# A change to a kernel

A Trainium2 kernel in raw Bass. Each change is traced through the code before it is run; then its result is given, and at the end why.

## The kernel

This version passes the check below. Parts that the changes do not touch are left out, as marked.

~~~python
from contextlib import ExitStack
# ... lines 2 to 7 stand in the diff
U8 = mybir.dt.uint8
ALU = mybir.AluOpType
ACT = mybir.ActivationFunctionType
AX = mybir.AxisListType
P = 128
EPS = 1e-5
MASKED = -float(2**104)
TURN = 4
class Stage:
    def __init__(self, eng, name, shift):
        self.eng, self.reg = eng, eng.alloc_register(name)
        eng.reg_mov(self.reg, TURN + shift + 1)
    def number(self, j):
        return j.at + 1 if j.turn is None else self.eng.snap(self.reg)
    def begin(self, j):
        if j.turn is not None:
            self.eng.reg_add(self.reg, self.reg, 1)
class Count:
    def __init__(self, at, turn=None):
        self.at, self.turn = at, turn
    def plus(self, n):
        return Count(self.at + n, self.turn)
    def times(self, factor, more=0):
        if self.turn is None:
            return factor * self.at + more
        return self.turn * (factor * TURN) + (factor * self.at + more)
    def rounds(self, slots):
        if self.turn is None:
            return self.at // slots
        return self.turn * (TURN // slots) + self.at // slots
    def slot(self, slots):
        return self.at % slots
    def at_least(self, n):
        least = self.at if self.turn is None else TURN + self.at
        assert self.turn is None or least >= n
        return least >= n
    def within(self, n):
        return self.turn is not None or 0 <= self.at < n
def run(eng, first, last, body):
    loop_from, loop_to = TURN, last // TURN * TURN - (TURN if last % TURN == 0 else 0)
    loop_to = min(loop_to, (last - 4) // TURN * TURN)
    for n in range(first, loop_from):
        body(Count(n))
    with eng.Fori(1, loop_to // TURN) as turn:
        for at in range(TURN):
            body(Count(at, turn))
    for n in range(loop_to, last):
        body(Count(n))
def build(nc, x, ctx, mask, g_attn, g_ffn, w_gate, w_exp, b_exp, out):
    B, S, D = x.shape
    M = ctx.shape[1]
    E = w_gate.shape[1]
    N = B * S
    KC = D // P
    MC = 3
    MP = M // MC
    SCALE = 1.0 / float(D) ** 0.5
    REGION = 4096
# ... lines 66 to 74 stand in the diff
            return stack.enter_context(nc.sbuf_tensor(name, shape, dt))
        def ps(name):
            return stack.enter_context(nc.psum_tensor(name, [P, 512], F32))
        def sem(name):
            return stack.enter_context(nc.semaphore(name))
        ident = sb("ident", [P, P])
        ones = sb("ones", [P, P])
        ones_bf = sb("ones_bf", [P, P], BF16)
        before = sb("before", [P, P], BF16)
        half = sb("half", [P, 1])
# ... lines 85 to 120 stand in the diff
        mv1 = sb("mv1", [S, 2, 2])
        ve1 = sb("ve1", [S, 2, 2])
        ln1 = sb("ln1", [S, 2, 2])
        st2 = sb("st2", [S, 2, 6])
        mv2 = sb("mv2", [S, 2, 2])
        ve2 = sb("ve2", [S, 2, 2])
        nmax = sb("nmax", [S, 2])
        nbias = sb("nbias", [S, 2])
        psum_row = sb("psum_row", [S, 2])
        rinv = sb("rinv", [S, 2])
        rscale = sb("rscale", [S, 2])
# ... lines 132 to 144 left out
        pay = sb("pay", [S, 4, 4])
        cnt_i = sb("cnt_i", [1, E], I32)
        til_i = sb("til_i", [1, E], I32)
# ... lines 148 to 155 stand in the diff
        t_base = sb("t_base", [1, TILES])
        tile_base = sb("tile_base", [1, TILES], I32)
        tile_expert = sb("tile_expert", [1, TILES], I32)
# ... lines 159 to 168 stand in the diff
        prob_ps = ps("prob_ps")
        xT_ps = ps("xT_ps")
# ... lines 171 to 174 left out
        valid_ps = small_ps[:, 256:256 + B]
        count_ps = small_ps[0:1, 300:300 + E]
# ... lines 177 to 185 stand in the diff
        list_ld = [sem(f"list_ld{i}") for i in range(4)]
# ... lines 187 to 192 stand in the diff
            sem(n) for n in ("st1_ok", "mv1_ok", "ve1_ok", "rs1_ok", "nm1_ok", "xn_ok"))
        xnT_mm, xnT_ok = sem("xnT_mm"), sem("xnT_ok")
        ctxT_mm = sem("ctxT_mm")
        ctxT_act, ctxT_dve = sem("ctxT_act"), sem("ctxT_dve")
        score_mm, max_ok, nbias_ok, pr_ok = sem("score_mm"), sem("max_ok"), sem("nbias_ok"), sem("pr_ok")
        prT_mm, prT_ok, read_mm = sem("prT_mm"), sem("prT_ok"), sem("read_mm")
        rinv_ok, rscale_ok, x2_ok = sem("rinv_ok"), sem("rscale_ok"), sem("x2_ok")
        st2_ok, mv2_ok, ve2_ok, rs2_ok, nm2_ok, xn2_ok, id_ok = (
            sem(n) for n in ("st2_ok", "mv2_ok", "ve2_ok", "rs2_ok", "nm2_ok", "xn2_ok", "id_ok"))
        xn2T_mm, xn2T_ok, lgT_mm, lgT_ok, lg_mm = (
            sem(n) for n in ("xn2T_mm", "xn2T_ok", "lgT_mm", "lgT_ok", "lg_mm"))
        lmax_ok, lsh_ok, lsum_ok, key_ok, kmax_ok, hot_ok = (
            sem(n) for n in ("lmax_ok", "lsh_ok", "lsum_ok", "key_ok", "kmax_ok", "hot_ok"))
# ... lines 206 to 211 stand in the diff
        block = stack.enter_context(nc.Block())
        @block.sync
# ... lines 214 to 246 stand in the diff
            for s in range(4):
                sp.wait_ge(list_st[s], 16 * (B // 4))
            sp.wait_ge(map_ok, 2)
            def tile(t):
                base = sp.value_load(tile_base[0:1, bass.ds(t.times(1), 1)], min_val=0, max_val=LIST - P)
                if t.at_least(4):
                    sp.wait_ge(take_ok, t.times(1, -3))
                sp.dma_start(li[:, bass.ds(t.times(1), 1), :].rearrange("p o c -> p (o c)"), lst[bass.ds(base, P), :]
                             ).then_inc(list_ld[t.slot(4)], 16)
            run(sp, 0, TILES, tile)
            for s in range(4):
                sp.wait_ge(out_st[s], 16 * ((TILES - s + 3) // 4))
        @block.gpsimd
        def _(pool):
            pool.memset(ident[:, :], 0.0).then_inc(const, 1)
            pool.memset(ones_bf[:, :], 1.0).then_inc(const, 1)
# ... lines 263 to 267 left out
            pool.affine_select(out=ident[:, :], in_=ident[:, :], compare_op=ALU.not_equal, fill=1.0, base=0,
                               pattern=[[-1, P]], channel_multiplier=1).then_inc(const, 1)
# ... lines 270 to 281 stand in the diff
                a = j.slot(2)
                if j.at_least(2):
                    pool.wait_ge(xn_ok, j.times(1, -1))
                spread(j, mv1[:, a, :], ve1[:, a, :], ln1[:, a, 0:1], ln1[:, a, 1:2], mv1_ok, ve1_ok, rs1_ok, nm1_ok)
            def name(j):
                b = j.slot(4)
                if j.at_least(4):
                    pool.wait_ge(list_st[b], j.rounds(4) * 16)
# ... lines 290 to 296 stand in the diff
                pool.wait_ge(scale_ok, now)
                filing.begin(j)
# ... lines 299 to 305 stand in the diff
                      allow_small_or_imprecise_dtypes=True).then_inc(const, 1)
            pool.iota(acc_f[:, :], [[REGION, E]], base=0, channel_multiplier=0,
                      allow_small_or_imprecise_dtypes=True).then_inc(const, 1)
            pool.wait_ge(const, 11)
            pool.affine_select(out=acc[:, :], in_=acc_f[:, :], compare_op=ALU.is_ge, fill=0.0, base=-(P - 1),
                               pattern=[[0, E]], channel_multiplier=1).then_inc(acc_ok, 1)
            pool.affine_select(out=upto[:, :, :], in_=ones[0:1, 0:E * E].rearrange("o (f e) -> o f e", e=E),
                               compare_op=ALU.is_ge, fill=0.0, base=0,
                               pattern=[[1, E], [-1, E]], channel_multiplier=0).then_inc(const, 1)
            pool.iota(tile_no[:, :, :], [[1, TILES], [0, E]], base=0, channel_multiplier=0,
# ... lines 316 to 324 stand in the diff
                if i.plus(2).within(B):
# ... lines 326 to 336 stand in the diff
            def gather(t):
                b = t.slot(4)
                now = gathering.number(t)
                if t.at_least(4):
                    pool.wait_ge(y_ok, now - 4)
                pool.wait_ge(take_ok, now)
                gathering.begin(t)
                pool.indirect_dma_start(rows[:, b, :], None, mid,
                                        bass.IndirectOffsetOnAxis(take[:, b:b + 1], 0)).then_inc(row_ld[b], 16)
            def scatter(t):
                b = t.slot(4)
                now = scattering.number(t)
                pool.wait_ge(put_ok, now)
                pool.wait_ge(y_ok, now)
                scattering.begin(t)
                pool.indirect_dma_start(out, bass.IndirectOffsetOnAxis(put[:, b:b + 1], 0), res[:, b, :], None,
                                        bounds_check=N - 1, oob_is_err=False).then_inc(out_st[b], 16)
            def tile(i):
                if i.plus(3).within(TILES):
                    gather(i.plus(3))
                if i.within(TILES):
                    scatter(i)
            run(pool, -3, TILES, tile)
        @block.scalar
        def _(act):
            act.wait_ge(gate_ld, 32)
# ... lines 363 to 377 stand in the diff
                j = i.plus(-1)
                if j.within(B):
                    act.wait_ge(xn2T_mm, j.times(1, 1))
                    if j.at_least(1):
                        act.wait_ge(lgT_mm, j.times(1))
                    act.activation(xn2T[:, :, :].rearrange("p k s -> p (k s)"), xT_ps[:, 0:KC * S], ACT.Copy
                                   ).then_inc(xn2T_ok, 1)
                j = i.plus(2)
                if j.within(B):
                    ctx_part(j, 2)
                    ctx_part(j, 3)
                j = i.plus(1)
# ... lines 390 to 399 stand in the diff
                    act.wait_ge(lgT_mm, j.times(1, 1))
                    if j.at_least(1):
                        act.wait_ge(lg_mm, j.times(1))
                    act.activation(lgT[:, :], lgT_ps, ACT.Copy).then_inc(lgT_ok, 1)
# ... lines 404 to 412 stand in the diff
            dve.tensor_scalar(mask_add[:, :], mask_u8[:, :], -1.0, -MASKED, ALU.add, ALU.mult).then_inc(mask_ok, 1)
            dve.tensor_reduce(any_valid[:, :], mask_u8[:, :], AX.X, ALU.max).then_inc(mask_ok, 1)
            aggregating1 = Stage(dve, "aggregating1", 2)
            aggregating2 = Stage(dve, "aggregating2", -1)
            def stats1(j):
                a = j.slot(2)
                dve.wait_ge(x_ld[j.slot(4)], j.rounds(4) * 16 + 16)
                dve.bn_stats(st1[:, a, :], x_sb[:, j.slot(4), :]).then_inc(st1_ok, 1)
            def aggregate1(j):
                a = j.slot(2)
                now = aggregating1.number(j)
                if j.at_least(2):
                    dve.wait_ge(nm1_ok, j.times(1, -1))
                dve.wait_ge(st1_ok, now)
                aggregating1.begin(j)
                dve.bn_aggr(mv1[:, a, :], st1[:, a, :]).then_inc(mv1_ok, 1)
# ... lines 429 to 459 stand in the diff
                dve.wait_ge(gv_ok, 1)
# ... lines 461 to 475 stand in the diff
                    dve.wait_ge(nm2_ok, j.times(1, -1))
                dve.wait_ge(st2_ok, now)
                aggregating2.begin(j)
                dve.bn_aggr(mv2[:, j.slot(2), :], st2[:, j.slot(2), :]).then_inc(mv2_ok, 1)
            def choose(j, part):
# ... lines 481 to 484 left out
                elif part == 1:
                    dve.wait_ge(lmax_ok, j.times(1, 1))
                    if j.at_least(2):
                        dve.wait_ge(lsum_ok, j.times(1, -1))
                    dve.tensor_scalar(lsh[:, a, :], lg_ps, lmax[:, :], None, ALU.subtract).then_inc(lsh_ok, 1)
# ... lines 490 to 514 left out
            def batch(i):
                read, gated, soon = i.plus(-1), i.plus(-2), i.plus(2)
# ... lines 517 to 533 left out
                if soon.within(B):
                    aggregate1(soon)
# ... lines 536 to 553 stand in the diff
                    apply1(soon)
                j = i.plus(1)
                if j.within(B):
                    a = j.slot(2)
                    dve.wait_ge(score_mm, j.times(1, 1))
                    dve.tensor_reduce(nmax[:, a:a + 1], score_ps[a][0:S, 0:M], AX.X, ALU.max, negate=True
                                      ).then_inc(max_ok, 1)
                    dve.wait_ge(max_ok, j.times(1, 1))
                    if j.at_least(2):
                        dve.wait_ge(pr_ok, j.times(1, -1))
                    dve.tensor_scalar(nbias[:, a:a + 1], nmax[:, a:a + 1], SCALE, None, ALU.mult).then_inc(nbias_ok, 1)
                if i.turn is None and i.at == -1:
# ... lines 566 to 588 left out
            step(dve.tensor_tensor(past_cum[:, :, :], past[:, :, :], cum_all, ALU.mult))
            step(dve.tensor_reduce(t_exp[:, :], past[:, :, :], AX.X, ALU.add))
            step(dve.tensor_reduce(t_start[:, :], past_cum[:, :, :], AX.X, ALU.max))
            step(dve.scalar_tensor_tensor(t_tmp[:, :], t_start[:, :], -float(P), tile_row[:, :], ALU.mult, ALU.add))
            step(dve.scalar_tensor_tensor(t_base[:, :], t_exp[:, :], float(REGION), t_tmp[:, :], ALU.mult, ALU.add))
            dve.tensor_scalar(tile_base[:, :], t_base[:, :], float(E * REGION), None, ALU.min).then_inc(map_ok, 1)
            dve.tensor_scalar(tile_expert[:, :], t_exp[:, :], float(E - 1), None, ALU.min).then_inc(map_ok, 1)
            def take_rows(t):
                dve.wait_ge(list_ld[t.slot(4)], t.rounds(4) * 16 + 16)
                if t.at_least(4):
                    dve.wait_ge(row_ld[t.slot(4)], t.rounds(4) * 16)
                dve.tensor_copy(take[:, t.slot(4):t.slot(4) + 1],
                                li[:, bass.ds(t.times(1), 1), 0:1].rearrange("p o c -> p (o c)")).then_inc(take_ok, 1)
            def tile(i):
                t = i.plus(4)
                if t.within(TILES):
                    take_rows(t)
                t = i.plus(1)
                if t.within(TILES):
# ... lines 608 to 614 stand in the diff
                    if t.at_least(2):
                        dve.wait_ge(rnT_mm, t.times(1, -1))
                    dve.tensor_scalar(rn[:, t.slot(2), :], rows[:, t.slot(4), :],
                                      li[:, bass.ds(t.times(1), 1), 2:3].rearrange("p o c -> p (o c)"),
                                      li[:, bass.ds(t.times(1), 1), 3:4].rearrange("p o c -> p (o c)"),
                                      ALU.mult, ALU.add).then_inc(rn_ok, 1)
                t = i
                if t.within(TILES):
                    b = t.slot(4)
                    if t.at_least(4):
                        dve.wait_ge(out_st[b], t.rounds(4) * 16)
                    dve.tensor_copy(put[:, b:b + 1], li[:, bass.ds(t.times(1), 1), 0:1].rearrange("p o c -> p (o c)")
                                    ).then_inc(put_ok, 1)
                    dve.wait_ge(y_mm, t.times(1, 1))
                    dve.scalar_tensor_tensor(res[:, b, :], y_ps[t.slot(2)][:, :],
                                             li[:, bass.ds(t.times(1), 1), 1:2].rearrange("p o c -> p (o c)"),
                                             rows[:, b, :], ALU.mult, ALU.add).then_inc(y_ok, 1)
            run(dve, -4, TILES, tile)
        @block.tensor
        def _(pe):
            turning_logits = Stage(pe, "turning_logits", -1)
            def ctx_turn(j, k):
                if k == 0:
                    pe.wait_ge(ctx_ld[j.slot(4)], j.rounds(4) * 16 + 16)
                if k == 0 and j.at_least(1):
                    pe.wait_ge(ctxT_act, j.times(3, -1))
                if k == 1 and j.at_least(1):
                    pe.wait_ge(ctxT_act, j.times(3))
                if k == 2:
                    pe.wait_ge(ctxT_act, j.times(3, 1))
                if k == 3:
# ... lines 646 to 666 stand in the diff
                a = j.slot(2)
                pe.wait_ge(xnT_ok, j.times(1, 1))
                pe.wait_ge(ctxT_act, j.times(3, 3))
                pe.wait_ge(ctxT_dve, j.times(1, 1))
# ... lines 671 to 678 stand in the diff
                pe.wait_ge(hot_ok, j.times(1, 1))
                pe.wait_ge(acc_ok, j.times(1, 1))
                pe.matmul(rank_ps, ones_bf[:, 0:S], acc[:, :], start=True, stop=False)
                pe.matmul(rank_ps, before[0:S, 0:S], hot[:, a, :], start=False, stop=True).then_inc(rank_mm, 1)
            def read_out(j, c):
                a = j.slot(2)
                if c == 0:
# ... lines 686 to 692 stand in the diff
            def batch(i):
# ... lines 694 to 712 stand in the diff
                    x2_turn(gated)
# ... lines 714 to 716 left out
                if now.within(B):
                    read_out(now, 1)
                if gated.within(B):
                    pe.wait_ge(xn2T_ok, gated.times(1, 1))
                    if gated.at_least(1):
                        pe.wait_ge(posm_ok, gated.times(1))
                    for k in range(KC):
                        last = pe.matmul(lgT_ps, wg_sb[:, k, :], xn2T[:, k, :], start=(k == 0), stop=(k == KC - 1))
                    last.then_inc(lgT_mm, 1)
                if turned.within(B):
                    x_turn(turned)
                if now.within(B):
                    read_out(now, 2)
                if gated.within(B):
                    pe.wait_ge(lgT_ok, turning_logits.number(gated))
                    turning_logits.begin(gated)
                    pe.transpose(lg_ps, lgT[:, :], ident[0:E, 0:E]).then_inc(lg_mm, 1)
# ... lines 734 to 741 stand in the diff
            pe.wait_ge(wg_ld, 16)
            pe.wait_ge(gv_ok, 1)
            run(pe, 0, B + 2, batch)
# ... lines 745 to 751 stand in the diff
                t = i.plus(1)
                if t.within(TILES):
                    a = t.slot(2)
                    pe.wait_ge(rn_ok, t.times(1, 1))
                    if t.at_least(2):
                        pe.wait_ge(rnT_ok, t.times(1, -1))
                    for k in range(KC):
                        last = pe.transpose(row_ps[a][:, k * P:(k + 1) * P], rn[:, a, k * P:(k + 1) * P], ident[:, :])
                    last.then_inc(rnT_mm, 1)
                t = i
                if t.within(TILES):
                    a = t.slot(2)
                    expert = pe.value_load(tile_expert[0:1, bass.ds(t.times(1), 1)], min_val=0, max_val=E - 1)
                    pe.wait_ge(rnT_ok, t.times(1, 1))
# ... lines 766 to 774 stand in the diff
def kernel(**inputs):
# ... lines 776 to 781 left out
    for name in _INS:
# ... lines 783 to 786 left out
        args.append(nc.dram_tensor(f"in_{name}", a.shape, _mybir.dt.from_np(a.dtype), kind="ExternalInput").ap())
    b, s, d = inputs["x"].shape
    out = nc.dram_tensor("out_rows", (b * s, d), _mybir.dt.float32, kind="ExternalOutput").ap()
# ... lines 790 to 792 left out
~~~

## The check

Each version is built for the chip and then run in the instruction-level simulator with its race detector on. The run must end, and the outputs must be finite and agree with the reference within bounds. A version can fail by a data race, a semaphore race, a deadlock, NaN or inf, wrong values, a read of memory that it has not written, or a refusal by the build. The simulator fills memory that was never written with NaN and refuses most reads of bytes that still belong to an earlier tile.

## Change 1, to the kernel above

~~~diff
--- before.py
+++ after.py
@@ -2,6 +2,7 @@
 import concourse.bass as bass
 from concourse import mybir
 F32 = mybir.dt.float32
+F32R = mybir.dt.float32r
 BF16 = mybir.dt.bfloat16
 I32 = mybir.dt.int32
 U32 = mybir.dt.uint32
@@ -66,9 +67,11 @@
     TILES = (N + E * (P - 1)) // P
     NO_TOKEN = N
     LIST = E * REGION + P
+    FILL = 64
     assert M == MC * MP and MP <= P and REGION >= N + P and B % TURN == 0 and S < P
     x_rows = x.rearrange("b s d -> (b s) d")
     mid = nc.dram_tensor("mid_rows", (N + 1, D), F32, kind="Internal").ap()
+    mask_rows = nc.dram_tensor("mask_rows", (B, M), BF16, kind="Internal").ap()
     lst = nc.dram_tensor("token_list", (LIST, 4), F32, kind="Internal").ap()
     with ExitStack() as stack:
         def sb(name, shape, dt=F32):
@@ -85,36 +88,37 @@
         eps = sb("eps", [P, 1])
         minus = sb("minus", [P, 1])
         token_ids = sb("token_ids", [P, B], I32)
+        b_pick = sb("b_pick", [3 * E, E, P], BF16)
         rev = sb("rev", [P, E])
         upto = sb("upto", [1, E, E])
         tile_no = sb("tile_no", [1, TILES, E])
         tile_row = sb("tile_row", [1, TILES])
-        fill = sb("fill", [P, LIST // P * 4])
-        fill_rows = fill[:, :].rearrange("p (r c) -> p r c", c=4)
-        zero_row = sb("zero_row", [1, D])
-        w_sb = sb("w_sb", [P, E * KC * D])
+        unused = sb("unused", [P, FILL, 4])
+        zeros = sb("zeros", [1, P])
+        w_raw = sb("w_raw", [P, 2, D])
+        w_hi = sb("w_hi", [P, E * KC * D], F32R)
+        w_lo = sb("w_lo", [P, E * KC * D], F32R)
         wg_sb = sb("wg_sb", [P, KC, E])
-        b_raw = sb("b_raw", [E * KC, P])
         b_part = [sb(f"b_part{i}", [E * KC, P], BF16) for i in range(3)]
-        b_rest = [sb(f"b_rest{i}", [E * KC, P]) for i in range(2)]
-        b3 = sb("b3", [3, E * D], BF16)
+        b_rows = sb("b_rows", [3 * E, D], BF16)
         mask_u8 = sb("mask_u8", [B, M], U8)
         mask_add = sb("mask_add", [B, M], BF16)
-        mask_row = sb("mask_row", [1, B * M], BF16)
+        mask_row = sb("mask_row", [1, 4, M], BF16)
         any_valid = sb("any_valid", [B, 1])
         any_diag = sb("any_diag", [B, B])
         gate_in = sb("gate_in", [P, 2])
         gate_th = sb("gate_th", [P, 2])
         gv = sb("gv", [P, B])
         x_sb = sb("x_sb", [S, 4, D])
-        ctx_sb = sb("ctx_sb", [MP, 4, MC, D])
-        xn = sb("xn", [S, 2, D])
-        xnT = sb("xnT", [P, 2, KC, S])
-        ctxT = sb("ctxT", [P, 2, KC, M])
-        pr = sb("pr", [S, 2, M])
-        prT = sb("prT", [MP, 2, MC, S])
-        x2 = sb("x2", [S, 2, D])
-        xn2 = sb("xn2", [S, 2, D])
+        ctx_sb = sb("ctx_sb", [P, 4, MC, D])
+        xn = sb("xn", [S, D])
+        xnT = sb("xnT", [P, KC, S])
+        ctxT = sb("ctxT", [P, KC, M])
+        pr = sb("pr", [S, M])
+        prT = sb("prT", [MP, MC, S])
+        x2 = sb("x2", [S, D])
+        xn2 = sb("xn2", [S, D])
+        b_raw, b_rest = xn2[0:E * KC, 0:P], [xn2[0:E * KC, (i + 1) * P:(i + 2) * P] for i in range(2)]
         xn2T = sb("xn2T", [P, KC, S])
         lgT = sb("lgT", [E, S])
         st1 = sb("st1", [S, 2, 6])
@@ -148,8 +152,8 @@
         til = sb("til", [1, E])
         cum3 = sb("cum3", [1, E, E])
         cum = sb("cum", [1, E])
-        past = sb("past", [1, TILES, E])
-        past_cum = sb("past_cum", [1, TILES, E])
+        past = xn[0:1, 0:TILES * E].rearrange("o (t e) -> o t e", e=E)
+        past_cum = xn2[0:1, 0:TILES * E].rearrange("o (t e) -> o t e", e=E)
         t_start = sb("t_start", [1, TILES])
         t_exp = sb("t_exp", [1, TILES])
         t_tmp = sb("t_tmp", [1, TILES])
@@ -159,10 +163,10 @@
         li = sb("li", [P, TILES, 4])
         take = sb("take", [P, 4], U32)
         put = sb("put", [P, 4], U32)
-        rows = sb("rows", [P, 4, D])
-        res = sb("res", [P, 4, D])
-        rn = sb("rn", [P, 2, D])
-        rnT = sb("rnT", [P, 2, D])
+        rows, res = ctx_sb[:, 0:4, 0, :], ctx_sb[:, 0:4, 1, :]
+        rn = w_raw
+        rnT_hi = sb("rnT_hi", [P, 2, D], F32R)
+        rnT_lo = sb("rnT_lo", [P, 2, D], F32R)
         ctx_ps = [ps("ctx_ps0"), ps("ctx_ps1")]
         score_ps = [ps("score_ps0"), ps("score_ps1")]
         read_ps = ps("read_ps")
@@ -177,9 +181,11 @@
         row_ps = [xT_ps, prob_ps]
         y_ps = score_ps
         gate_ld, wg_ld, b_ld, mask_ld = sem("gate_ld"), sem("wg_ld"), sem("b_ld"), sem("mask_ld")
-        w_ld = sem("w_ld")
+        w_ld = [sem(f"w_ld{i}") for i in range(2)]
+        w_hi_ok, w_lo_ok = sem("w_hi_ok"), sem("w_lo_ok")
         x_ld = [sem(f"x_ld{i}") for i in range(4)]
         ctx_ld = [sem(f"ctx_ld{i}") for i in range(4)]
+        mask_in = [sem(f"mask_in{i}") for i in range(4)]
         fill_st, zero_st, mask_mv, b_mv = sem("fill_st"), sem("zero_st"), sem("mask_mv"), sem("b_mv")
         mid_st = [sem(f"mid_st{i}") for i in range(2)]
         list_st = [sem(f"list_st{i}") for i in range(4)]
@@ -187,6 +193,7 @@
         row_ld = [sem(f"row_ld{i}") for i in range(4)]
         out_st = [sem(f"out_st{i}") for i in range(4)]
         const = sem("const")
+        pick_ok = sem("pick_ok")
         fill_ok, zero_ok, mask_ok, b_ok = sem("fill_ok"), sem("zero_ok"), sem("mask_ok"), sem("b_ok")
         set_dve, any_ok, valid_mm, th_ok, gv_ok = (sem(n) for n in ("set_dve", "any_ok", "valid_mm", "th_ok", "gv_ok"))
         st1_ok, mv1_ok, ve1_ok, rs1_ok, nm1_ok, xn_ok = (
@@ -206,6 +213,7 @@
         linv_ok, scale_ok, rank_mm, acc_ok, posm_ok, posf_ok, pos_ok = (
             sem(n) for n in ("linv_ok", "scale_ok", "rank_mm", "acc_ok", "posm_ok", "posf_ok", "pos_ok"))
         count_mm, map_step, map_ok = sem("count_mm"), sem("map_step"), sem("map_ok")
+        rnT_hi_ok = sem("rnT_hi_ok")
         take_ok, put_ok, rn_ok, rnT_mm, rnT_ok, y_mm, y_ok = (
             sem(n) for n in ("take_ok", "put_ok", "rn_ok", "rnT_mm", "rnT_ok", "y_mm", "y_ok"))
         CONSTS = 14
@@ -214,33 +222,47 @@
         def _(sp):
             def load(j):
                 sp.dma_start(x_sb[:, j.slot(4), :], x_rows[bass.ds(j.times(S), S), :]).then_inc(x_ld[j.slot(4)], 16)
-                sp.dma_start(ctx_sb[:, j.slot(4), :, :],
+                sp.dma_start(ctx_sb[0:MP, j.slot(4), :, :],
                              ctx[bass.ds(j.times(1), 1), :, :].rearrange("o (c p) d -> p (o c) d", c=MC)
                              ).then_inc(ctx_ld[j.slot(4)], 16)
+            def load_mask(j):
+                sp.dma_start(mask_row[:, j.slot(4), :], mask_rows[bass.ds(j.times(1), 1), :]
+                             ).then_inc(mask_in[j.slot(4)], 16)
             sp.dma_start(mask_u8[:, :], mask).then_inc(mask_ld, 16)
             load(Count(0))
             sp.dma_start(gate_in[:, 0:1], g_attn.rearrange("(a b) -> a b", a=1).to_broadcast([P, 1])).then_inc(gate_ld, 16)
             sp.dma_start(gate_in[:, 1:2], g_ffn.rearrange("(a b) -> a b", a=1).to_broadcast([P, 1])).then_inc(gate_ld, 16)
             load(Count(1))
             sp.wait_ge(mask_ok, 2)
-            sp.dma_start(mask_row[:, :].rearrange("o (b m) -> o b m", b=B), mask_add[:, :]).then_inc(mask_mv, 16)
+            sp.dma_start(mask_rows, mask_add[:, :]).then_inc(mask_mv, 16)
+            sp.wait_ge(mask_mv, 16)
+            for j in range(4):
+                load_mask(Count(j))
             sp.dma_start(wg_sb[:, :, :], w_gate.rearrange("(k p) e -> p k e", p=P)).then_inc(wg_ld, 16)
-            sp.dma_start(b_raw[:, :], b_exp.rearrange("e (c f) -> (e c) f", f=P)).then_inc(b_ld, 16)
+            sp.dma_start(b_raw, b_exp.rearrange("e (c f) -> (e c) f", f=P)).then_inc(b_ld, 16)
             load(Count(2))
             load(Count(3))
             sp.wait_ge(fill_ok, 2)
-            sp.dma_start(lst.rearrange("(p r) c -> p (r c)", p=P), fill[:, :]).then_inc(fill_st, 16)
+            sp.dma_start(lst[0:E * REGION, :].rearrange("(p n r) c -> p n (r c)", p=P, r=FILL),
+                         unused[:, :, :].rearrange("p (n r) c -> p n (r c)", n=1).to_broadcast([P, E * REGION // (P * FILL), FILL * 4])
+                         ).then_inc(fill_st, 16)
+            sp.dma_start(lst[E * REGION:LIST, :], unused[:, 0, :]).then_inc(fill_st, 16)
             sp.wait_ge(zero_ok, 1)
-            sp.dma_start(mid[N:N + 1, :], zero_row[:, :]).then_inc(zero_st, 16)
+            sp.dma_start(mid[N:N + 1, :].rearrange("o (k p) -> o k p", p=P),
+                         zeros[:, :].rearrange("o (k p) -> o k p", k=1).to_broadcast([1, KC, P])).then_inc(zero_st, 16)
             for i in range(3):
                 sp.wait_ge(b_ok, (1, 3, 5)[i])
-                sp.dma_start(b3[i:i + 1, :].rearrange("o (a f) -> o a f", f=P), b_part[i][:, :]).then_inc(b_mv, 16)
+                sp.dma_start(b_rows[i * E:(i + 1) * E, :].rearrange("e (k p) -> e k p", p=P), b_part[i][:, :]
+                             ).then_inc(b_mv, 16)
             def batch(i):
-                sp.dma_start(w_sb[:, bass.ds(i.times(D), D)], w_exp[bass.ds(i.times(P), P), :]).then_inc(w_ld, 16)
+                if i.at_least(2):
+                    sp.wait_ge(w_lo_ok, i.times(1, -1))
+                sp.dma_start(w_raw[:, i.slot(2), :], w_exp[bass.ds(i.times(P), P), :]).then_inc(w_ld[i.slot(2)], 16)
                 sp.wait_ge(x2_ok, i.times(1, 1))
-                sp.dma_start(mid[bass.ds(i.times(S), S), :], x2[:, i.slot(2), :]).then_inc(mid_st[i.slot(2)], 16)
+                sp.dma_start(mid[bass.ds(i.times(S), S), :], x2[:, :]).then_inc(mid_st[i.slot(2)], 16)
                 if i.plus(4).within(B):
                     load(i.plus(4))
+                    load_mask(i.plus(4))
             run(sp, 0, B, batch)
             for s in range(2):
                 sp.wait_ge(mid_st[s], 16 * (B // 2))
@@ -270,12 +292,18 @@
             filing = Stage(pool, "filing", -2)
             gathering = Stage(pool, "gathering", 3)
             scattering = Stage(pool, "scattering", 0)
-            def spread(j, mv, ve, rstd, shift, mv_ok, ve_ok, rs_ok, nm_ok):
+            def split(w):
+                pool.tensor_tensor(w_lo[:, bass.ds(w.times(D), D)], w_raw[:, w.slot(2), :],
+                                   w_hi[:, bass.ds(w.times(D), D)].bitcast(F32), ALU.subtract).then_inc(w_lo_ok, 1)
+            def spread(j, mv, ve, rstd, shift, mv_ok, ve_ok, rs_ok, nm_ok, w=None):
                 pool.wait_ge(mv_ok, j.times(1, 1))
                 pool.tensor_tensor(ve[:, 0:1], mv[:, 1:2], eps[0:S, :], ALU.add).then_inc(ve_ok, 1)
                 pool.tensor_tensor(ve[:, 1:2], mv[:, 0:1], minus[0:S, :], ALU.mult).then_inc(ve_ok, 1)
                 pool.wait_ge(ve_ok, j.times(2, 2))
                 pool.tensor_tensor(rstd, ve[:, 0:1], half[0:S, :], ALU.pow).then_inc(rs_ok, 1)
+                if w is not None:
+                    pool.wait_ge(w_ld[w.slot(2)], w.rounds(2) * 16 + 16)
+                    pool.wait_ge(w_hi_ok, w.times(1, 1))
                 pool.wait_ge(rs_ok, j.times(1, 1))
                 pool.tensor_tensor(shift, ve[:, 1:2], rstd, ALU.mult).then_inc(nm_ok, 1)
             def stats1(j):
@@ -290,7 +318,11 @@
                 pool.tensor_copy(pay[:, b, 0:1], token_ids[0:S, bass.ds(j.times(1), 1)]).then_inc(id_ok, 1)
             def stats2(j):
                 a, b = j.slot(2), j.slot(4)
-                spread(j, mv2[:, a, :], ve2[:, a, :], pay[:, b, 2:3], pay[:, b, 3:4], mv2_ok, ve2_ok, rs2_ok, nm2_ok)
+                w = j.plus(-2)
+                spread(j, mv2[:, a, :], ve2[:, a, :], pay[:, b, 2:3], pay[:, b, 3:4], mv2_ok, ve2_ok, rs2_ok, nm2_ok,
+                       w if w.within(B) else None)
+                if w.within(B):
+                    split(w)
             def file(j):
                 now = filing.number(j)
                 pool.wait_ge(pos_ok, now)
@@ -299,7 +331,7 @@
                 pool.indirect_dma_start(lst, bass.IndirectOffsetOnAxis(pos[:, j.slot(4):j.slot(4) + 1], 0),
                                         pay[:, j.slot(4), :], None).then_inc(list_st[j.slot(4)], 16)
             pool.iota(token_ids[:, :], [[S, B]], base=0, channel_multiplier=1).then_inc(const, 1)
-            pool.memset(zero_row[:, :], 0.0).then_inc(zero_ok, 1)
+            pool.memset(zeros[:, :], 0.0).then_inc(zero_ok, 1)
             pool.affine_select(out=before[:, :], in_=ones_bf[:, :], compare_op=ALU.is_gt, fill=0.0, base=0,
                                pattern=[[1, P]], channel_multiplier=-1).then_inc(const, 1)
             pool.iota(rev[:, :], [[-1, E]], base=E, channel_multiplier=0,
@@ -316,9 +348,14 @@
                       allow_small_or_imprecise_dtypes=True).then_inc(const, 1)
             pool.iota(tile_row[:, :], [[P, TILES]], base=0, channel_multiplier=0,
                       allow_small_or_imprecise_dtypes=True).then_inc(const, 1)
-            pool.memset(fill[:, :], 0.0).then_inc(fill_ok, 1)
+            pool.memset(b_pick[:, :, :], 0.0).then_inc(pick_ok, 1)
+            for i in range(3):
+                pool.wait_ge(pick_ok, i + 1)
+                pool.affine_select(out=b_pick[:, :, :], in_=b_pick[:, :, :], compare_op=ALU.not_equal, fill=1.0,
+                                   base=-E * i, pattern=[[-1, E], [0, P]], channel_multiplier=1).then_inc(pick_ok, 1)
+            pool.memset(unused[:, :, :], 0.0).then_inc(fill_ok, 1)
             pool.wait_ge(fill_ok, 1)
-            pool.memset(fill_rows[:, :, 0:1], float(NO_TOKEN)).then_inc(fill_ok, 1)
+            pool.memset(unused[:, :, 0:1], float(NO_TOKEN)).then_inc(fill_ok, 1)
             def batch(i):
                 if i.plus(-1).within(B):
                     stats2(i.plus(-1))
@@ -326,11 +363,15 @@
                     stats1(i.plus(2))
                 if i.plus(-2).within(B):
                     if i.plus(-2).at == 0 and i.turn is None:
-                        pool.wait_ge(fill_st, 16)
+                        pool.wait_ge(fill_st, 32)
                     file(i.plus(-2))
                 if i.within(B):
                     name(i)
             run(pool, -2, B + 2, batch)
+            for w in (Count(B - 2), Count(B - 1)):
+                pool.wait_ge(w_ld[w.slot(2)], w.rounds(2) * 16 + 16)
+                pool.wait_ge(w_hi_ok, w.times(1, 1))
+                split(w)
             pool.wait_ge(zero_st, 16)
             for s in range(2):
                 pool.wait_ge(mid_st[s], 16 * (B // 2))
@@ -363,15 +404,20 @@
             act.activation(gate_th[:, :], gate_in[:, :], ACT.Tanh).then_inc(th_ok, 1)
             def ctx_part(j, k):
                 act.wait_ge(ctxT_mm, j.times(4, k + 1))
-                if k == 0 and j.at_least(2):
-                    act.wait_ge(score_mm, j.times(1, -1))
-                act.activation(ctxT[:, j.slot(2), k, :], ctx_ps[k % 2][:, 0:M], ACT.Copy).then_inc(ctxT_act, 1)
+                if k == 0 and j.at_least(1):
+                    act.wait_ge(score_mm, j.times(1))
+                act.activation(ctxT[:, k, :], ctx_ps[k % 2][:, 0:M], ACT.Copy).then_inc(ctxT_act, 1)
             def batch(i):
                 j = i.plus(-2)
+                w = j
+                if w.within(B):
+                    act.wait_ge(w_ld[w.slot(2)], w.rounds(2) * 16 + 16)
                 if j.within(B):
                     act.wait_ge(lsh_ok, j.times(1, 1))
                     act.activation(lexp[:, :], lsh[:, j.slot(2), :], ACT.Exp,
                                    accum_out=lsum[:, j.slot(2):j.slot(2) + 1]).then_inc(lsum_ok, 1)
+                if w.within(B):
+                    act.activation(w_hi[:, bass.ds(w.times(D), D)], w_raw[:, w.slot(2), :], ACT.Copy).then_inc(w_hi_ok, 1)
                 j = i.plus(2)
                 if j.within(B):
                     ctx_part(j, 0)
@@ -390,10 +436,11 @@
                 if j.within(B):
                     a = j.slot(2)
                     act.wait_ge(nbias_ok, j.times(1, 1))
+                    if j.at_least(1):
+                        act.wait_ge(prT_mm, j.times(1))
                     if j.at_least(2):
-                        act.wait_ge(prT_mm, j.times(1, -1))
                         act.wait_ge(rinv_ok, j.times(1, -1))
-                    act.activation(pr[:, a, :], score_ps[a][0:S, 0:M], ACT.Exp, bias=nbias[:, a:a + 1], scale=SCALE,
+                    act.activation(pr[:, :], score_ps[a][0:S, 0:M], ACT.Exp, bias=nbias[:, a:a + 1], scale=SCALE,
                                    accum_out=psum_row[:, a:a + 1]).then_inc(pr_ok, 1)
                 j = i.plus(-1)
                 if j.within(B):
@@ -404,9 +451,17 @@
                 j = i.plus(2)
                 if j.within(B):
                     act.wait_ge(xnT_mm, j.times(1, 1))
-                    act.activation(xnT[:, j.slot(2), :, :].rearrange("p k s -> p (k s)"), xT_ps[:, 0:KC * S],
+                    if j.at_least(1):
+                        act.wait_ge(score_mm, j.times(1))
+                    act.activation(xnT[:, :, :].rearrange("p k s -> p (k s)"), xT_ps[:, 0:KC * S],
                                    ACT.Copy).then_inc(xnT_ok, 1)
             run(act, -2, B + 2, batch)
+            def tile(t):
+                act.wait_ge(rnT_mm, t.times(1, 1))
+                if t.at_least(2):
+                    act.wait_ge(y_mm, t.times(1, -1))
+                act.activation(rnT_hi[:, t.slot(2), :], row_ps[t.slot(2)][:, :], ACT.Copy).then_inc(rnT_hi_ok, 1)
+            run(act, 0, TILES, tile)
         @block.vector
         def _(dve):
             dve.wait_ge(mask_ld, 16)
@@ -429,31 +484,31 @@
             def apply1(j):
                 a = j.slot(2)
                 dve.wait_ge(nm1_ok, j.times(1, 1))
-                if j.at_least(2):
-                    dve.wait_ge(xnT_mm, j.times(1, -1))
-                dve.tensor_scalar(xn[:, a, :], x_sb[:, j.slot(4), :], ln1[:, a, 0:1], ln1[:, a, 1:2],
+                if j.at_least(1):
+                    dve.wait_ge(xnT_mm, j.times(1))
+                dve.tensor_scalar(xn[:, :], x_sb[:, j.slot(4), :], ln1[:, a, 0:1], ln1[:, a, 1:2],
                                   ALU.mult, ALU.add).then_inc(xn_ok, 1)
             def apply2(j):
                 a, b = j.slot(2), j.slot(4)
                 dve.wait_ge(nm2_ok, j.times(1, 1))
-                if j.at_least(2):
-                    dve.wait_ge(xn2T_mm, j.times(1, -1))
-                dve.tensor_scalar(xn2[:, a, :], x2[:, a, :], pay[:, b, 2:3], pay[:, b, 3:4],
+                if j.at_least(1):
+                    dve.wait_ge(xn2T_mm, j.times(1))
+                dve.tensor_scalar(xn2[:, :], x2[:, :], pay[:, b, 2:3], pay[:, b, 3:4],
                                   ALU.mult, ALU.add).then_inc(xn2_ok, 1)
             def set_up():
                 dve.wait_ge(mask_ok, 2)
                 dve.wait_ge(const, 11)
                 dve.tensor_scalar(any_diag[:, :], ident[0:B, 0:B], any_valid[:, :], None, ALU.mult).then_inc(any_ok, 1)
                 dve.wait_ge(b_ld, 16)
-                dve.tensor_copy(b_part[0][:, :], b_raw[:, :]).then_inc(b_ok, 1)
+                dve.tensor_copy(b_part[0][:, :], b_raw).then_inc(b_ok, 1)
                 dve.wait_ge(b_ok, 1)
-                dve.tensor_tensor(b_rest[0][:, :], b_raw[:, :], b_part[0][:, :], ALU.subtract).then_inc(b_ok, 1)
+                dve.tensor_tensor(b_rest[0], b_raw, b_part[0][:, :], ALU.subtract).then_inc(b_ok, 1)
                 dve.wait_ge(b_ok, 2)
-                dve.tensor_copy(b_part[1][:, :], b_rest[0][:, :]).then_inc(b_ok, 1)
+                dve.tensor_copy(b_part[1][:, :], b_rest[0]).then_inc(b_ok, 1)
                 dve.wait_ge(b_ok, 3)
-                dve.tensor_tensor(b_rest[1][:, :], b_rest[0][:, :], b_part[1][:, :], ALU.subtract).then_inc(b_ok, 1)
+                dve.tensor_tensor(b_rest[1], b_rest[0], b_part[1][:, :], ALU.subtract).then_inc(b_ok, 1)
                 dve.wait_ge(b_ok, 4)
-                dve.tensor_copy(b_part[2][:, :], b_rest[1][:, :]).then_inc(b_ok, 1)
+                dve.tensor_copy(b_part[2][:, :], b_rest[1]).then_inc(b_ok, 1)
                 dve.wait_ge(valid_mm, 1)
                 dve.wait_ge(th_ok, 1)
                 dve.tensor_scalar(gv[:, :], valid_ps, gate_th[:, 0:1], None, ALU.mult).then_inc(gv_ok, 1)
@@ -461,15 +516,16 @@
                 dve.wait_ge(acc_ok, 1)
             def residual(j):
                 a = j.slot(2)
-                if j.at_least(2):
-                    dve.wait_ge(mid_st[a], j.rounds(2) * 16)
+                if j.at_least(1):
+                    before = j.plus(-1)
+                    dve.wait_ge(mid_st[before.slot(2)], before.rounds(2) * 16 + 16)
                 dve.wait_ge(rscale_ok, j.times(1, 1))
                 dve.wait_ge(read_mm, j.times(1, 1))
-                dve.scalar_tensor_tensor(x2[:, a, :], read_ps[0:S, :], rscale[:, a:a + 1], x_sb[:, j.slot(4), :],
+                dve.scalar_tensor_tensor(x2[:, :], read_ps[0:S, :], rscale[:, a:a + 1], x_sb[:, j.slot(4), :],
                                          ALU.mult, ALU.add).then_inc(x2_ok, 1)
             def stats2(j):
                 dve.wait_ge(x2_ok, j.times(1, 1))
-                dve.bn_stats(st2[:, j.slot(2), :], x2[:, j.slot(2), :]).then_inc(st2_ok, 1)
+                dve.bn_stats(st2[:, j.slot(2), :], x2[:, :]).then_inc(st2_ok, 1)
             def aggregate2(j):
                 now = aggregating2.number(j)
                 if j.at_least(2):
@@ -536,18 +592,18 @@
                 j = i
                 if j.within(B):
                     dve.wait_ge(prT_mm, j.times(1, 1))
-                    if j.at_least(2):
-                        dve.wait_ge(read_mm, j.times(1, -1))
-                    dve.tensor_copy(prT[:, j.slot(2), :, :].rearrange("p c s -> p (c s)"), prob_ps[0:MP, 0:MC * S]
+                    if j.at_least(1):
+                        dve.wait_ge(read_mm, j.times(1))
+                    dve.tensor_copy(prT[:, :, :].rearrange("p c s -> p (c s)"), prob_ps[0:MP, 0:MC * S]
                                     ).then_inc(prT_ok, 1)
                 if read.within(B):
                     apply2(read)
                 j = i.plus(2)
                 if j.within(B):
                     dve.wait_ge(ctxT_mm, j.times(4, 2))
-                    if j.at_least(2):
-                        dve.wait_ge(score_mm, j.times(1, -1))
-                    dve.tensor_copy(ctxT[:, j.slot(2), 1, :], ctx_ps[1][:, 0:M]).then_inc(ctxT_dve, 1)
+                    if j.at_least(1):
+                        dve.wait_ge(score_mm, j.times(1))
+                    dve.tensor_copy(ctxT[:, 1, :], ctx_ps[1][:, 0:M]).then_inc(ctxT_dve, 1)
                 if gated.within(B):
                     place(gated)
                 if soon.within(B):
@@ -608,7 +664,9 @@
                     dve.wait_ge(rnT_mm, t.times(1, 1))
                     if t.at_least(2):
                         dve.wait_ge(y_mm, t.times(1, -1))
-                    dve.tensor_copy(rnT[:, t.slot(2), :], row_ps[t.slot(2)][:, :]).then_inc(rnT_ok, 1)
+                    dve.wait_ge(rnT_hi_ok, t.times(1, 1))
+                    dve.tensor_tensor(rnT_lo[:, t.slot(2), :], row_ps[t.slot(2)][:, :],
+                                      rnT_hi[:, t.slot(2), :].bitcast(F32), ALU.subtract).then_inc(rnT_ok, 1)
                 t = i.plus(2)
                 if t.within(TILES):
                     dve.wait_ge(row_ld[t.slot(4)], t.rounds(4) * 16 + 16)
@@ -646,21 +704,21 @@
                     pe.wait_ge(ctxT_dve, j.times(1, 1))
                 for c in range(MC):
                     last = pe.transpose(ctx_ps[k % 2][:, c * MP:(c + 1) * MP],
-                                        ctx_sb[:, j.slot(4), c, k * P:(k + 1) * P], ident[0:MP, 0:MP])
+                                        ctx_sb[0:MP, j.slot(4), c, k * P:(k + 1) * P], ident[0:MP, 0:MP])
                 last.then_inc(ctxT_mm, 1)
             def x_turn(j):
                 pe.wait_ge(xn_ok, j.times(1, 1))
                 if j.turn is not None or j.at - 2 >= 1:
                     pe.wait_ge(xn2T_ok, j.times(1, -2))
                 for k in range(KC):
-                    last = pe.transpose(xT_ps[:, k * S:(k + 1) * S], xn[:, j.slot(2), k * P:(k + 1) * P],
+                    last = pe.transpose(xT_ps[:, k * S:(k + 1) * S], xn[:, k * P:(k + 1) * P],
                                         ident[0:S, 0:S])
                 last.then_inc(xnT_mm, 1)
             def x2_turn(j):
                 pe.wait_ge(xn2_ok, j.times(1, 1))
                 pe.wait_ge(xnT_ok, j.times(1, 3) if j.turn is not None else min(j.at + 3, B))
                 for k in range(KC):
-                    last = pe.transpose(xT_ps[:, k * S:(k + 1) * S], xn2[:, j.slot(2), k * P:(k + 1) * P],
+                    last = pe.transpose(xT_ps[:, k * S:(k + 1) * S], xn2[:, k * P:(k + 1) * P],
                                         ident[0:S, 0:S])
                 last.then_inc(xn2T_mm, 1)
             def scores(j):
@@ -671,8 +729,9 @@
                 if j.at_least(2):
                     pe.wait_ge(pr_ok, j.times(1, -1))
                 for k in range(KC):
-                    pe.matmul(score_ps[a][0:S, 0:M], xnT[:, a, k, :], ctxT[:, a, k, :], start=(k == 0), stop=False)
-                pe.matmul(score_ps[a][0:S, 0:M], ones_bf[0:1, 0:S], mask_row[0:1, bass.ds(j.times(M), M)],
+                    pe.matmul(score_ps[a][0:S, 0:M], xnT[:, k, :], ctxT[:, k, :], start=(k == 0), stop=False)
+                pe.wait_ge(mask_in[j.slot(4)], j.rounds(4) * 16 + 16)
+                pe.matmul(score_ps[a][0:S, 0:M], ones_bf[0:1, 0:S], mask_row[0:1, j.slot(4), :],
                           start=False, stop=True).then_inc(score_mm, 1)
             def ranks(j):
                 a = j.slot(2)
@@ -686,7 +745,7 @@
                     pe.wait_ge(prT_ok, j.times(1, 1))
                     if j.at_least(1):
                         pe.wait_ge(x2_ok, j.times(1))
-                last = pe.matmul(read_ps[0:S, :], prT[:, a, c, :], ctx_sb[:, j.slot(4), c, :],
+                last = pe.matmul(read_ps[0:S, :], prT[:, c, :], ctx_sb[0:MP, j.slot(4), c, :],
                                  start=(c == 0), stop=(c == MC - 1))
                 if c == MC - 1:
                     last.then_inc(read_mm, 1)
@@ -694,19 +753,19 @@
                 scored, now, turned, gated = i.plus(1), i, i.plus(2), i.plus(-1)
                 if scored.within(B):
                     scores(scored)
-                if i.plus(-2).within(B):
-                    ranks(i.plus(-2))
                 if now.within(B):
                     pe.wait_ge(pr_ok, now.times(1, 1))
                     if now.at_least(1):
                         pe.wait_ge(prT_ok, now.times(1))
                     for c in range(MC):
-                        last = pe.transpose(prob_ps[0:MP, c * S:(c + 1) * S], pr[:, now.slot(2), c * MP:(c + 1) * MP],
+                        last = pe.transpose(prob_ps[0:MP, c * S:(c + 1) * S], pr[:, c * MP:(c + 1) * MP],
                                             ident[0:S, 0:S])
                     last.then_inc(prT_mm, 1)
                 if turned.within(B):
                     ctx_turn(turned, 0)
                     ctx_turn(turned, 1)
+                if i.plus(-2).within(B):
+                    ranks(i.plus(-2))
                 if now.within(B):
                     read_out(now, 0)
                 if gated.within(B):
@@ -734,8 +793,6 @@
             pe.wait_ge(const, 7)
             for n in range(-2, 0):
                 batch(Count(n))
-                if n == -2:
-                    pe.wait_ge(mask_mv, 16)
             pe.wait_ge(any_ok, 1)
             pe.matmul(valid_ps, ones[0:B, :], any_diag[:, :], start=True, stop=True).then_inc(valid_mm, 1)
             pe.wait_ge(const, CONSTS - 3)
@@ -745,7 +802,8 @@
             pe.wait_ge(acc_ok, B + 1)
             pe.wait_ge(posm_ok, B)
             pe.matmul(count_ps, ones_bf[0:S, 0:1], acc[0:S, :], start=True, stop=True).then_inc(count_mm, 1)
-            pe.wait_ge(w_ld, 16 * B)
+            pe.wait_ge(w_lo_ok, B)
+            pe.wait_ge(pick_ok, 4)
             pe.wait_ge(b_mv, 48)
             pe.wait_ge(map_ok, 2)
             def tile(i):
@@ -766,9 +824,12 @@
                     if t.at_least(2):
                         pe.wait_ge(y_ok, t.times(1, -1))
                     for k in range(KC):
-                        pe.matmul(y_ps[a][:, :], rnT[:, a, k * P:(k + 1) * P],
-                                  w_sb[:, bass.ds(expert * (KC * D) + k * D, D)], start=(k == 0), stop=False)
-                    pe.matmul(y_ps[a][:, :], ones_bf[0:3, :], b3[:, bass.ds(expert * D, D)],
+                        chunk = bass.ds(expert * (KC * D) + k * D, D)
+                        hi, lo = rnT_hi[:, a, k * P:(k + 1) * P], rnT_lo[:, a, k * P:(k + 1) * P]
+                        pe.matmul(y_ps[a][:, :], hi, w_hi[:, chunk], start=(k == 0), stop=False)
+                        pe.matmul(y_ps[a][:, :], lo, w_hi[:, chunk], start=False, stop=False)
+                        pe.matmul(y_ps[a][:, :], hi, w_lo[:, chunk], start=False, stop=False)
+                    pe.matmul(y_ps[a][:, :], b_pick[:, bass.ds(expert, 1), :].rearrange("q o p -> q (o p)"), b_rows[:, :],
                               start=False, stop=True).then_inc(y_mm, 1)
             run(pe, -1, TILES, tile)
 _INS = ["x", "ctx_2048", "mask_BxS2_bk0", "g_xattn", "g_ffn", "L0_ffn_Wg", "L0_ffn_W", "L0_ffn_b"]
~~~

### Trace

1. Hunks in order.
   - F32R dtype; FILL; DRAM `mask_rows`.
   - SBUF: `b_pick`, `unused`, `zeros`, `w_raw`, `w_hi`, `w_lo`, `b_rows`. `xn`, `xnT`, `ctxT`, `pr`, `prT`, `x2`, `xn2` fall to one slot. `b_raw`/`b_rest` alias `xn2`, `past` aliases `xn`, `past_cum` aliases `xn2`, `rows`/`res` alias `ctx_sb`, `rn` aliases `w_raw`.
   - Semaphores: `w_ld[2]`, `w_hi_ok`, `w_lo_ok`, `mask_in[4]`, `pick_ok`, `rnT_hi_ok`.
   - SP: mask through DRAM, broadcast fills, `b_rows`, throttled weight loads.
   - Pool: `split`, `b_pick`, new waits in `spread`.
   - ACT: `w_hi`, single-slot waits, `rnT_hi` loop.
   - DVE: single-slot waits, `rnT_lo`.
   - PE: `ranks` moved, three F32R products per chunk, bias through `b_pick`.

2. Shapes. `unused` viewed as [P,1,256] broadcasts to E*4096/8192 copies, which cover `lst[0:E*REGION]`; the last P rows come from `unused[:, 0, :]`. Two DMAs give `fill_st` 32 and Pool waits 32. `zeros` repeated KC times fills the row `mid[N]`. The `b_part[i]` order (e k), p matches "e k p". Each shape agrees.

3. `b_pick`: the affine value is p - e - E*i, so 1.0 lands at p = E*i + e for i = 0, 1, 2. Each in-place step waits `pick_ok` i+1 and PE waits 4. The stationary operand for one expert is [3E, P] with three rows of ones, against `b_rows` [3E, D]: the sum of the three bias parts. Correct.

4. Mask. SP waits `mask_mv` 16 before reading `mask_rows`. Slot j%4 is read by `scores(j)` after `mask_in[j%4]` reaches 16*(j//4)+16. The reload for i+4 comes after `x2_ok` i+1, which follows `read_mm`, `prT`, `pr` and `score_mm` of i. The removed PE wait on `mask_mv` is replaced.

5. Single slots.
   - `ctxT`, `xnT`: writers of j wait `score_mm` j, that is scores(j-1). In PE batch i, scores(i+1) comes first, and writers of i+2 follow. No cycle.
   - `xn`: apply1(j) waits `xnT_mm` j.
   - `pr`: act waits `prT_mm` j.
   - `prT`: DVE waits `read_mm` j; read_out(j-1) belongs to the PE batch before.
   - `xn2`: apply2(j) waits `xn2T_mm` j.
   - `x2`: residual(j) waits `mid_st` of j-1. For j=1: slot 0, rounds 0, value 16; for j=2: slot 1, 16; for j=4 at turn 1, at 0: at becomes -1, slot 1, rounds 2-1 = 1, value 32. Right. Reads of `x2` by stats2 and apply2 are on DVE itself, and residual's wait on `rscale_ok` covers them. The local name `before` shadows the tensor only inside `residual`.

6. Could SP's weight throttle deadlock? SP batch i waits `w_lo_ok` i-1, i.e. split(i-2), before it stores mid(i). Split(i-2) sits in Pool stats2(i), which needs `mv2_ok` i+1, hence residual(i), hence mid(i-1), which SP has already issued. It needs `w_ld` of i-2, issued in SP batch i-2, and `w_hi_ok`, from ACT batch i after `lsh_ok` of i-2. None needs mid(i). The first case: SP batch 2 waits for split(0) in stats2(2), Pool batch 3. The last: SP batch B-1 waits B-2, and the run supplies splits 0..B-3. The two left are done after the run. No cycle in the printed lines; where `stats1` is called on DVE is left out.

7. Should the move of `ranks` worry? It still waits `hot_ok` and `acc_ok`. DVE batch i copies prT, then ctxT chunk 1, then calls `place`, and PE now issues prob transposes and ctx turns before ranks. The order matches. lgT(i-1) still waits `posm_ok` afterward.

8. Weights. For w, ACT writes `w_hi`, Pool waits `w_ld` and `w_hi_ok`, then writes `w_lo`. In the loop at at=0, w = 4t-3: slot 1, rounds 2t-2, so 16*(2t-1). Correct. SP overwrites a slot only after the split two back.

9. Aliases. `b_raw` and `b_rest` occupy columns 0..3P of `xn2`, read by DVE set-up before apply2(0), and set-up's wait on `gv_ok` covers those reads. `past` and `past_cum` are written past the PE count matmul; by the Trainium skill's TensorE page, matmuls complete in program order, so earlier transposes are done. `rows` is gathered after `take_ok`, itself after `map_ok`, hence after the last read_out. `res` likewise.

10. `rn = w_raw` is the tightest. Who still reads `w_raw`? split(B-2) from slot 0 and split(B-1) from slot 1. DVE writes rn(0) after `row_ld[0]`; it does not itself wait for `w_lo_ok` B. Only PE waits that, and PE's transposes come after rn. Is the read ordered? gather(0) is issued by Pool behind both splits in its queue, behind waits on `zero_st`, `mid_st` and `take_ok`. Those waits do not themselves prove the splits finished. The Trainium skill's GPSIMD page warns that completion does not hold back the next Pool instruction across cores, and its PSUM page calls the GpSimd queue strict FIFO. So the chain split, gather, `row_ld`, DVE rests on Pool queue order, with a whole DMA between. In time, the list load and gather are microseconds after the splits. It holds if queue order carries through the gather; it is the one access without a completion wait.

11. Tile phase. ACT reads `row_ps[a]` after `rnT_mm`, DVE after `rnT_hi_ok`, PE rewrites after `rnT_ok` t-1: one engine per bank at a time. `rnT_hi` and `rnT_lo` are reused after `y_mm` t-1. DVE subtract has one PSUM input. hi*hi + lo*hi + hi*lo keeps near-fp32 precision. The start flag is on k=0 of the first product only.

12. Space. The full total cannot be formed since S, M and E are not printed; the aliases and single slots offset part of the doubled weights.

13. Forecast: the counts close and no deadlock is visible. The riskiest new access is the DVE write of `rn` over `w_raw`, ordered by Pool queue order through the gather and `row_ld`; a race report there is the main alternative. A pass is expected.

Verdict before the run: it passes the check (chance of passing: 68 in 100).

### Result

The version failed with a data race.

~~~text
RaceCondition: Single-core race (core 0)
WRITE(w_raw) without proper synchronization with prior op READ(w_raw) which is Pool instruction #378, but this WRITE is only synchronized with Pool instructions through #375.
Prior Instruction I-1018 :  PL TensorTensor wait:S[w_hi_ok]>=31 out=[dt.float32r@w_lo_set+15360:[[16384, 128], [1, 512]]] in=[dt.float32@w_raw_set:[[1024, 128], [1, 512]], dt.float32@w_hi_set+15360:[[16384, 128], [1, 512]]] op=AluOpType.subtract  update:S[w_lo_ok]++1
Current Instruction I-2479 : DVE TensorScalarPtr wait:S[row_ld0]>=16 out=[dt.float32@w_raw_set:[[1024, 128], [1, 512]]] in=[dt.float32@ctx_sb_set:[[6144, 128], [1, 512]], dt.float32@li_set+2:[[140, 128], [1, 1]], dt.float32@li_set+3:[[140, 128], [1, 1]]] op0=AluOpType.mult reverse0=False op1=AluOpType.add reverse1=False apply_transpose=False is_tensor_scalar_addr=False is_scalar_tensor_tensor=False is_tensor_tensor_scan=False negate_second_output=False  update:S[rn_ok]++1
~~~

## Trying a fix

Step 10 found it. Pool #378 subtracts from `w_raw` slot 0 into `w_lo+15360`, chunk 30: split(B-2). DVE's I-2479, waiting on `row_ld0`, knows Pool only through #375. Pool's queue order proves no completion; DVE needs `w_lo_ok` at B, which covers both slots.

~~~diff
--- before.py
+++ after.py
@@ -688,4 +688,5 @@
                                              li[:, bass.ds(t.times(1), 1), 1:2].rearrange("p o c -> p (o c)"),
                                              rows[:, b, :], ALU.mult, ALU.add).then_inc(y_ok, 1)
+            dve.wait_ge(w_lo_ok, B)
             run(dve, -4, TILES, tile)
         @block.tensor
~~~

The B-th `w_lo_ok` increment comes from split(B-1), after split(B-2), and each split waited on `w_hi_ok` and `w_ld`, so every reader and writer of `w_raw` is ordered before `rn`. No cycle appears: both last splits precede Pool's waits for `take_ok`, and need only batch work that DVE has finished. The count closes at B. The remaining risk is a second fault later in the tile phase, such as a race or a value outside the bounds. Chance of passing: 85 in 100.

The patched version passed the check.

The patched version passed, which confirms that DVE lacked only a completion wait on the late splits; it was not run on a chip. The patch cures the fault and keeps the `rn` alias. It gives up the overlap of the first `take_rows` copies with the last splits. A wait directly before the `rn` write in `tile` would order the same pair; no run tested that place.

## Why change 1 failed

A buffer handed to a new writer on another engine needs a wait that follows its last read's completion. The GPSIMD page of the Trainium skill ties completion to what waits on the instruction's semaphore, so a DMA issued later from Pool's queue proves nothing about a split that Pool has neither waited for nor drained. Before the change `rn` was its own tensor, which no Pool instruction read.

On a chip, the GPSIMD page of the Trainium skill says completion does not hold back the next Pool instruction and the cores are not synchronised. Whether a split could outlast the gather on a chip was not run.

The trace in hindsight. Step 10 found the exact pair, saying "Those waits do not themselves prove the splits finished", then closed it on "It holds if queue order carries through the gather". That condition is false in the check: the gather does not show the splits finished, so `row_ld` tells DVE nothing of them, as the race report shows. The step had just cited the page's warning that completion does not hold back the next Pool instruction. `pe.wait_ge(w_lo_ok, B)` stands on PE alone, which shows which wait DVE lacked; the patched version gives DVE the same one.

Its timing remark is also unsupported: "the list load and gather are microseconds after the splits". SP's first list load waits `list_st` and `map_ok`, neither of which follows the last two splits. Time would not have settled a race report in any case.

Step 13 ranked this access first and still forecast a pass. The `w_ld` value in step 8 and splits 0..B-3 in step 6 hold.

To carry over. When a later phase's buffer is aliased onto one that Pool compute reads, check that a new writer on another engine waits, directly or through a chain, for a semaphore increment that shows the last such read complete, such as that read's own. A DMA issued later from the Pool queue does not supply it where Pool has neither waited for that read nor drained before issuing the DMA.
